# Start-up of the gated attention/MoE block reworked: input loads split at two tiles and redistributed over three DMA queues, layer-norm statistics in two parts, normalised tiles produced one trip earlier in three slots

A Trainium2 kernel in raw Bass, reviewed for correctness before it was run.

## The reference

~~~python
import numpy as np
import jax
import jax.numpy as jnp
def _softmax(x, axis=-1):
    return jax.nn.softmax(x, axis=axis)
def _gelu(x):
    return jax.nn.gelu(x, approximate=True)
def _silu(x):
    return jax.nn.silu(x)
def _sigmoid(x):
    return jax.nn.sigmoid(x)
def _layernorm(x, axis=-1, eps=1e-05):
    m = jnp.mean(x, axis=axis, keepdims=True)
    v = jnp.var(x, axis=axis, keepdims=True)
    return (x - m) / jnp.sqrt(v + eps)
def _scatter_add(tgt, idx, src, axis=0):
    return tgt.at[idx].add(src)
def _segment_sum(src, seg, n):
    return jax.ops.segment_sum(src, seg, n)
kernel_name = 'mk_flamingo_gated_d1_seqx_r8_2be15c'
def setup_inputs(seed: int=0):
    np.random.seed(seed)
    _w = jnp.asarray
    def _rec_inputs():
        import jax
        import jax.numpy as jnp
        _rk = jax.random.key(seed)
        x = -0.0002928 + 1 * jax.random.normal(jax.random.fold_in(_rk, 1), (8, 128, 128), jnp.float32)
        _lenS = 128 - jax.random.randint(jax.random.fold_in(_rk, 7), (8,), 0, max(1, 128 // 4) + 1, jnp.int32)
        _lenS2 = 128 - jax.random.randint(jax.random.fold_in(_rk, 8), (8,), 0, max(1, 128 // 4) + 1, jnp.int32)
        _ctx_1024P = jax.random.normal(jax.random.fold_in(_rk, 11), (8, 16, 128), jnp.float32)
        _ctx_1024c = jax.random.dirichlet(jax.random.fold_in(_rk, 511), 0.3 * jnp.ones((16,), jnp.float32), (8, 128))
        _ctx_1024t = jnp.einsum('bsk,bkd->bsd', _ctx_1024c, _ctx_1024P)
        _ctx_1024t = _ctx_1024t * jax.lax.rsqrt(jnp.mean(jnp.square(_ctx_1024t)) + 1e-12) * 0.953939
        ctx_1024 = -1.39393e-06 + 0.999914 * (_ctx_1024t + 0.3 * jax.random.normal(jax.random.fold_in(_rk, 611), (8, 128, 128), jnp.float32))
        _g = jax.random.normal(jax.random.fold_in(_rk, 9001), (2, 1), jnp.float32)
        _g = jnp.sign(_g) * jnp.maximum(jnp.abs(_g), 1.0) + (_g == 0) * 1.0
        g_xattn = _g[0]
        g_ffn = _g[1]
        return (x, ctx_1024, g_xattn, g_ffn)
    x, ctx_1024, g_xattn, g_ffn = _rec_inputs()
    def _L0_xattn_setup():
        import jax, jax.numpy as jnp
        import numpy as np
        MODEL_DIM = 128
        NUM_HEADS = 16
        HEAD_DIM = MODEL_DIM // NUM_HEADS
        SCALE = HEAD_DIM ** (-0.5)
        key = jax.random.key(seed)
        ks = jax.random.split(key, 8)
        B, LQ, LC = (2, 256, 256)
        std = MODEL_DIM ** (-0.5)
        return {'query': jax.random.normal(ks[0], (B, LQ, MODEL_DIM), jnp.float32), 'context': jax.random.normal(ks[1], (B, LC, MODEL_DIM), jnp.float32), 'Wq': jax.random.normal(ks[2], (MODEL_DIM, MODEL_DIM), jnp.float32) * std, 'bq': jnp.zeros((MODEL_DIM,), jnp.float32), 'Wkv': jax.random.normal(ks[3], (MODEL_DIM, 2 * MODEL_DIM), jnp.float32) * std, 'bkv': jnp.zeros((2 * MODEL_DIM,), jnp.float32), 'Wout': jax.random.normal(ks[4], (MODEL_DIM, MODEL_DIM), jnp.float32) * std, 'bout': jnp.zeros((MODEL_DIM,), jnp.float32)}
    _L0_xattn_all = _L0_xattn_setup()
    _L0_xattn_in = {k: v for k, v in _L0_xattn_all.items() if k in ('Wq', 'bq', 'Wkv', 'bkv', 'Wout', 'bout')}
    del _L0_xattn_all
    def _L0_ffn_setup():
        import jax, jax.numpy as jnp
        import numpy as np
        TOP_K = 2
        EPS = 1e-09
        key = jax.random.key(seed)
        ks = jax.random.split(key, 6)
        B, T, D, H, E = (4, 256, 128, 256, 8)
        x = jax.random.normal(ks[0], (B, T, D), dtype=jnp.float32)
        Wg = jax.random.normal(ks[1], (E, D), dtype=jnp.float32) * 0.02
        W1 = jax.random.normal(ks[2], (E, 2 * H, D), dtype=jnp.float32) * 0.02
        b1 = jax.random.normal(ks[3], (E, 2 * H), dtype=jnp.float32) * 0.02
        Wo = jax.random.normal(ks[4], (D, H), dtype=jnp.float32) * 0.02
        bo = jax.random.normal(ks[5], (D,), dtype=jnp.float32) * 0.02
        return {'x': x, 'Wg': Wg, 'W1': W1, 'b1': b1, 'Wo': Wo, 'bo': bo}
    _L0_ffn_all = _L0_ffn_setup()
    _L0_ffn_in = {k: v for k, v in _L0_ffn_all.items() if k in ('Wg', 'W1', 'b1', 'Wo', 'bo')}
    del _L0_ffn_all
    return {'x': x, 'ctx_1024': ctx_1024, 'g_xattn': g_xattn, 'g_ffn': g_ffn, 'L0_xattn_Wq': _L0_xattn_in['Wq'], 'L0_xattn_bq': _L0_xattn_in['bq'], 'L0_xattn_Wkv': _L0_xattn_in['Wkv'], 'L0_xattn_bkv': _L0_xattn_in['bkv'], 'L0_xattn_Wout': _L0_xattn_in['Wout'], 'L0_xattn_bout': _L0_xattn_in['bout'], 'L0_ffn_Wg': _L0_ffn_in['Wg'], 'L0_ffn_W1': _L0_ffn_in['W1'], 'L0_ffn_b1': _L0_ffn_in['b1'], 'L0_ffn_Wo': _L0_ffn_in['Wo'], 'L0_ffn_bo': _L0_ffn_in['bo']}
def reference(x, ctx_1024, g_xattn, g_ffn, L0_xattn_Wq, L0_xattn_bq, L0_xattn_Wkv, L0_xattn_bkv, L0_xattn_Wout, L0_xattn_bout, L0_ffn_Wg, L0_ffn_W1, L0_ffn_b1, L0_ffn_Wo, L0_ffn_bo):
    import jax
    import jax.numpy as jnp
    def _L0_xattn_ref(query, context, Wq, bq, Wkv, bkv, Wout, bout):
        import jax, jax.numpy as jnp
        import numpy as np
        MODEL_DIM = 128
        NUM_HEADS = 16
        HEAD_DIM = MODEL_DIM // NUM_HEADS
        SCALE = HEAD_DIM ** (-0.5)
        B, LQ, _ = query.shape
        LC = context.shape[1]
        H, D = (NUM_HEADS, HEAD_DIM)
        q = query @ Wq + bq
        kv = context @ Wkv + bkv
        kv = kv.reshape(B, LC, H, D, 2)
        k = jnp.transpose(kv[..., 0], (0, 2, 1, 3))
        v = jnp.transpose(kv[..., 1], (0, 2, 1, 3))
        q = jnp.transpose(q.reshape(B, LQ, H, D), (0, 2, 1, 3))
        scores = jnp.einsum('bhid,bhjd->bhij', q, k) * SCALE
        attn = jax.nn.softmax(scores, axis=-1)
        out = jnp.einsum('bhij,bhjd->bhid', attn, v)
        out = jnp.transpose(out, (0, 2, 1, 3)).reshape(B, LQ, H * D)
        return out @ Wout + bout
    def _L0_ffn_ref(x, Wg, W1, b1, Wo, bo):
        import jax, jax.numpy as jnp
        import numpy as np
        TOP_K = 2
        EPS = 1e-09
        E = Wg.shape[0]
        gate_logits = jnp.einsum('btd,ed->bte', x, Wg)
        gate_scores = jax.nn.softmax(gate_logits, axis=-1)
        topk_val, topk_idx = jax.lax.top_k(gate_scores, TOP_K)
        topk_val = topk_val / (topk_val.sum(axis=-1, keepdims=True) + EPS)
        comb = (jax.nn.one_hot(topk_idx, E, dtype=x.dtype) * topk_val[..., None]).sum(axis=-2)
        out = jnp.zeros_like(x)
        for e in range(E):
            h = jnp.einsum('btd,hd->bth', x, W1[e]) + b1[e]
            a, b = jnp.split(h, 2, axis=-1)
            g = a * jax.nn.sigmoid(b)
            eo = jnp.einsum('bth,dh->btd', g, Wo) + bo
            out = out + eo * comb[..., e:e + 1]
        return out
    x = x + jnp.tanh(g_xattn[0]) * _L0_xattn_ref(_layernorm(x, axis=-1), ctx_1024, L0_xattn_Wq, L0_xattn_bq, L0_xattn_Wkv, L0_xattn_bkv, L0_xattn_Wout, L0_xattn_bout)
    x = x + jnp.tanh(g_ffn[0]) * _L0_ffn_ref(_layernorm(x, axis=-1), L0_ffn_Wg, L0_ffn_W1, L0_ffn_b1, L0_ffn_Wo, L0_ffn_bo)
    return x
_drawn_inputs = setup_inputs
def setup_inputs(seed=0):
    import zlib
    import numpy as np
    out = dict(_drawn_inputs(seed))
    spreads = {'L0_xattn_bq': (0.0, 0.456), 'L0_xattn_bkv': (0.0, 0.1), 'L0_xattn_bout': (0.0, 0.1)}
    factors = {'L0_ffn_Wg': 2.881, 'L0_ffn_b1': 26.724, 'L0_ffn_bo': 2.779}
    for name, (base, spread) in spreads.items():
        noise = np.random.default_rng([zlib.crc32(name.encode()), seed]).standard_normal(out[name].shape)
        drawn = base * np.exp(spread * noise) if base else spread * noise
        out[name] = jnp.asarray(drawn.astype(out[name].dtype))
    for name, factor in factors.items():
        out[name] = (out[name] * factor).astype(out[name].dtype)
    return out
~~~

## The kernel before

This version passed the check below.

~~~python
import concourse.bass as bass
from concourse import mybir
from contextlib import ExitStack
def flamingo_gated_block(nc, x, ctx_in, g_xattn, g_ffn, Wq, bq, Wkv, bkv, Wout, bout, Wg, W1, b1, Wo, bo, out):
    fp32, fp32r, u32 = mybir.dt.float32, mybir.dt.float32r, mybir.dt.uint32
    ALU, ACT, AX = mybir.AluOpType, mybir.ActivationFunctionType, mybir.AxisListType
    T, P, D = x.shape
    NH = 16
    HD = D // NH
    NG = 4
    HG = NH // NG
    GP = P // NG
    SCALE = float(HD) ** -0.5
    NE, H2, _ = W1.shape
    NC = H2 // P
    HH = H2 // 2
    PH = HH // NC
    LN_EPS, TOP_EPS = 1e-5, 1e-9
    RB = 4
    PAIRS = NE // 2
    es = ExitStack()
    with es:
        def sb(name, shape, dt=fp32):
            return es.enter_context(nc.sbuf_tensor(name, shape, dt))
        def sem(name):
            return es.enter_context(nc.semaphore(name))
        xs = sb("xs", [P, T, D])
        cs = sb("cs", [P, T, D])
        wq = sb("wq", [D, D])
        wkv = sb("wkv", [D, 2 * D])
        wout = sb("wout", [D, D])
        wo = sb("wo", [D, HH])
        wg = sb("wg", [NE, D])
        w1 = sb("w1", [P, NE, NC * D])
        b1s = sb("b1s", [P, NE, NC])
        bqk = sb("bqk", [D, 3])
        bvb = sb("bvb", [P, 2 * D])
        boutb = sb("boutb", [P, D])
        bob = sb("bob", [P, D])
        gates = sb("gates", [P, 2])
        ident = sb("ident", [P, P])
        head_mask = sb("head_mask", [P, HG])
        row_mask = sb("row_mask", [P, HG])
        ones_r = sb("ones_r", [P, NG, P], fp32r)
        group_mask = sb("group_mask", [P, NG])
        half_pow = sb("half_pow", [P, T])
        iota8 = sb("iota8", [P, NE])
        tanh_g = sb("tanh_g", [P, 2])
        wqk = sb("wqk", [D, 2, D])
        wv = sb("wv", [D, D])
        wout_t = sb("wout_t", [D, D])
        wo_t = sb("wo_t", [D, HH])
        woT = sb("woT", [P, 2, D])
        wgT = sb("wgT", [D, NE])
        bob_t = sb("bob_t", [P, D])
        stats = sb("stats", [P, T, 6])
        mv = sb("mv", [P, T, 2])
        var_eps = sb("var_eps", [P, T])
        rstd = sb("rstd", [P, T])
        xn = sb("xn", [P, 2, D])
        xcT = sb("xcT", [D, 2, 2 * P])
        qk = sb("qk", [D, 2, 2, P])
        qk_hi = sb("qk_hi", [D, 3, 2, P], fp32r)
        qk_lo = sb("qk_lo", [D, 3, 2, P], fp32r)
        q_hi_m = sb("q_hi_m", [D, 3, HG, P], fp32r)
        q_lo_m = sb("q_lo_m", [D, 3, HG, P], fp32r)
        k_hi_m = sb("k_hi_m", [D, 2, HG, P], fp32r)
        v_pad = sb("v_pad", [P, 3, NH, GP])
        neg_max = sb("neg_max", [P, 2, P])
        max_m = sb("max_m", [P, 2, HG, P], fp32r)
        probs = sb("probs", [P, 2, NG, HG * P])
        o_sb = sb("o_sb", [P, 2, NG, P])
        rden = sb("rden", [P, NH])
        att = sb("att", [P, 2, D])
        attT = sb("attT", [D, 2, P])
        x1 = sb("x1", [P, T, D])
        stats2 = sb("stats2", [P, 2, 6])
        mv2 = sb("mv2", [P, 2, 2])
        var2 = sb("var2", [P, 2])
        rstd2 = sb("rstd2", [P, 2])
        xn2 = sb("xn2", [P, 2, D])
        xn2T = sb("xn2T", [D, 2, P])
        x_hi = sb("x_hi", [D, T, P], fp32r)
        x_lo = sb("x_lo", [D, T, P], fp32r)
        lg = sb("lg", [P, T, NE])
        lmax = sb("lmax", [P, RB])
        lsub = sb("lsub", [P, RB, NE])
        pe8 = sb("pe8", [P, RB, NE])
        psum8 = sb("psum8", [P, RB])
        prec8 = sb("prec8", [P, RB])
        pr8 = sb("pr8", [P, RB, NE])
        top8 = sb("top8", [P, RB, 8])
        idx8 = sb("idx8", [P, RB, 8], u32)
        idxf = sb("idxf", [P, RB, 2])
        s2 = sb("s2", [P, RB])
        r2 = sb("r2", [P, RB])
        w2 = sb("w2", [P, RB, 2])
        eq8 = sb("eq8", [P, 2, RB, NE])
        comb = sb("comb", [P, T, NE])
        scomb = sb("scomb", [P, T])
        wsum = sb("wsum", [P, NE, NC])
        w1b = sb("w1b", [P, NE, NC])
        w1a = sb("w1a", [P, 2, NC * D])
        w_hi = sb("w_hi", [D, NE, H2], fp32r)
        w_lo = sb("w_lo", [D, NE, H2], fp32r)
        sig = sb("sig", [P, 3, 2, HH])
        gl = sb("gl", [P, 4, HH])
        gacc = sb("gacc", [P, 2, HH])
        gsum = sb("gsum", [P, 2, HH])
        gb = sb("gb", [P, HH])
        gT = sb("gT", [P, 2, 2, P])
        y = sb("y", [P, 2, D])
        ps = es.enter_context(nc.psum_tensor("ps", [P, 8, 512], fp32))
        MXB, SCB, PVB, AB, WB, OB = 0, 2, 4, 5, 6, 7
        d_x = [sem(f"d_x{n}") for n in range(2)]
        d_c = [sem(f"d_c{n}") for n in range(2)]
        d_w1 = [sem(f"d_w1_{n}") for n in range(4)]
        d_out = [sem(f"d_out{n}") for n in range(2)]
        d_g, d_wq, d_wkv, d_bqk, d_bv, d_bout, d_wout, d_wo, d_wg, d_bo, d_b1 = [
            sem(n) for n in ("d_g", "d_wq", "d_wkv", "d_bqk", "d_bv", "d_bout", "d_wout", "d_wo", "d_wg", "d_bo",
                             "d_b1")]
        (s_setup, s_AT, s_AP, s_MX, s_mT, s_SC, s_PV, s_OT, s_aT, s_OP, s_XT, s_RT, s_WT, s_FF, s_GT, s_WO) = [
            sem(n) for n in ("s_setup", "s_AT", "s_AP", "s_MX", "s_mT", "s_SC", "s_PV", "s_OT", "s_aT", "s_OP",
                             "s_XT", "s_RT", "s_WT", "s_FF", "s_GT", "s_WO")]
        (a_tanh, a_setup, a_xc, a_hi, a_exp, a_o, a_aT, a_xT, a_lg, a_re, a_wh, a_sig, a_gT) = [
            sem(n) for n in ("a_tanh", "a_setup", "a_xc", "a_hi", "a_exp", "a_o", "a_aT", "a_xT", "a_lg", "a_re",
                             "a_wh", "a_sig", "a_gT")]
        (v_chain, v_masks, v_wqk, v_var, v_xres, v_xn, v_qk, v_v, v_lo, v_max, v_mm, v_at, v_x1, v_var2, v_xn2,
         v_x2, v_sub, v_comb, v_b1, v_wo, v_wl, v_woT, v_ones, v_g, v_gs, v_y) = [
            sem(n) for n in ("v_chain", "v_masks", "v_wqk", "v_var", "v_xres", "v_xn", "v_qk", "v_v", "v_lo",
                             "v_max", "v_mm", "v_at", "v_x1", "v_var2", "v_xn2", "v_x2", "v_sub", "v_comb",
                             "v_b1", "v_wo", "v_wl", "v_woT", "v_ones", "v_g", "v_gs", "v_y")]
        (p_zero, p_ident, p_const, p_rstd, p_km, p_qh, p_ql, p_rstd2, p_wa, p_acc) = [
            sem(n) for n in ("p_zero", "p_ident", "p_const", "p_rstd", "p_km", "p_qh", "p_ql", "p_rstd2", "p_wa",
                             "p_acc")]
        block = es.enter_context(nc.Block())
        def bc(ap, n):
            return ap.unsqueeze(2).to_broadcast([ap.shape[0], ap.shape[1], n])
        def rep(ap, n):
            return ap.unsqueeze(1).to_broadcast([ap.shape[0], n, ap.shape[1]])
        iters = range(-2, T + 2)
        def on(t):
            return 0 <= t < T
        w1_at = {-2: [0, 1, 2], -1: [3, 4, 5], 0: [6], 1: [7]}
        def turned(i):
            return sum(len(w1_at.get(j, [])) for j in range(-2, i + 1))
        @block.sync
        def _(sp):
            xt, ct, h = x.rearrange("t p d -> p t d"), ctx_in.rearrange("t p d -> p t d"), T // 2
            w1t = W1.rearrange("e (p c) d -> p e (c d)", c=NC)
            sp.dma_start(xs[:, 0:h], xt[:, 0:h]).then_inc(d_x[0], 16)
            sp.dma_start(cs[:, 0:h], ct[:, 0:h]).then_inc(d_c[0], 16)
            sp.dma_start(wq[:, :], Wq).then_inc(d_wq, 16)
            sp.dma_start(xs[:, h:T], xt[:, h:T]).then_inc(d_x[1], 16)
            sp.dma_start(cs[:, h:T], ct[:, h:T]).then_inc(d_c[1], 16)
            for n in range(4):
                sp.dma_start(w1[:, 2 * n:2 * n + 2, :], w1t[:, 2 * n:2 * n + 2, :]).then_inc(d_w1[n], 16)
            for t in range(T):
                sp.wait_ge(v_y, t + 1)
                sp.dma_start(out[t], y[:, t % 2, :]).then_inc(d_out[t % 2], 16)
            for n in range(2):
                sp.wait_ge(d_out[n], 16 * (T // 2))
        @block.gpsimd
        def _(pool):
            nc.gpsimd.memset(ident[:, :], 0.0).then_inc(p_zero, 1)
            pool.wait_ge(p_zero, 1)
            nc.gpsimd.affine_select(out=ident[:, :], in_=ident[:, :], compare_op=ALU.not_equal, fill=1.0, base=0,
                                    pattern=[[-1, P]], channel_multiplier=1).then_inc(p_ident, 1)
            nc.gpsimd.memset(half_pow[:, :], -0.5).then_inc(p_const, 1)
            for e in range(NE):
                last = nc.gpsimd.memset(iota8[:, e:e + 1], float(e))
            last.then_inc(p_const, 1)
            nc.gpsimd.memset(v_pad[:, :, :, :], 0.0).then_inc(p_const, 1)
            nc.gpsimd.memset(neg_max[:, :, :], 0.0).then_inc(p_const, 1)
            pool.wait_ge(p_const, 4)
            nc.gpsimd.memset(v_pad[:, :, :, HD:HD + 1], 1.0).then_inc(p_const, 1)
            pool.wait_ge(v_var, 1)
            nc.gpsimd.tensor_tensor(rstd[:, :], var_eps[:, :], half_pow[:, :], ALU.pow).then_inc(p_rstd, 1)
            def biased_w1(e):
                pool.wait_ge(v_b1, e + 1)
                if e >= 2:
                    pool.wait_ge(s_WT, e - 1)
                nc.gpsimd.tensor_tensor(w1a[:, e % 2, :].rearrange("p (c d) -> p c d", c=NC),
                                        w1[:, e, :].rearrange("p (c d) -> p c d", c=NC),
                                        bc(w1b[:, e, :], D), ALU.add).then_inc(p_wa, 1)
            def masked(t):
                hm = bc(head_mask[:, :], P)
                if t == 0:
                    pool.wait_ge(v_masks, 1)
                pool.wait_ge(a_hi, t + 1)
                if t >= 2:
                    pool.wait_ge(s_MX, NG * (t - 1))
                nc.gpsimd.tensor_tensor(k_hi_m[:, t % 2], rep(qk_hi[:, t % 3, 1, :].bitcast(fp32), HG), hm,
                                        ALU.mult).then_inc(p_km, 1)
                if t >= 3:
                    pool.wait_ge(s_SC, NG * (t - 2))
                nc.gpsimd.tensor_tensor(q_hi_m[:, t % 3], rep(qk_hi[:, t % 3, 0, :].bitcast(fp32), HG), hm,
                                        ALU.mult).then_inc(p_qh, 1)
                pool.wait_ge(v_lo, t + 1)
                nc.gpsimd.tensor_tensor(q_lo_m[:, t % 3], rep(qk_lo[:, t % 3, 0, :].bitcast(fp32), HG), hm,
                                        ALU.mult).then_inc(p_ql, 1)
            for i in iters:
                for e in w1_at.get(i, []):
                    biased_w1(e)
                if on(i + 2):
                    masked(i + 2)
                if on(i - 1):
                    t = i - 1
                    pool.wait_ge(v_var2, t + 1)
                    nc.gpsimd.tensor_tensor(rstd2[:, t % 2:t % 2 + 1], var2[:, t % 2:t % 2 + 1],
                                            half_pow[:, 0:1], ALU.pow).then_inc(p_rstd2, 1)
            for t in range(T):
                for e in range(1, NE - 2):
                    pool.wait_ge(v_g, NE * t + e + 1)
                    if e > 1:
                        pool.wait_ge(p_acc, (NE - 3) * t + e - 1)
                    nc.gpsimd.tensor_tensor(gacc[:, t % 2, :], gacc[:, t % 2, :], gl[:, e % 4, :],
                                            ALU.add).then_inc(p_acc, 1)
        @block.scalar
        def _(act):
            act.dma_start(gates[:, 0:1], g_xattn.partition_broadcast(P)).then_inc(d_g, 16)
            act.dma_start(gates[:, 1:2], g_ffn.partition_broadcast(P)).then_inc(d_g, 16)
            act.dma_start(wkv[:, :], Wkv).then_inc(d_wkv, 16)
            act.dma_start(bqk[:, 0:1], bq.unsqueeze(1)).then_inc(d_bqk, 16)
            act.dma_start(bqk[:, 1:3], bkv.rearrange("(d two) -> d two", two=2)).then_inc(d_bqk, 16)
            act.dma_start(bvb[:, :], bkv.partition_broadcast(P)).then_inc(d_bv, 16)
            act.dma_start(boutb[:, :], bout.partition_broadcast(P)).then_inc(d_bout, 16)
            act.dma_start(wout[:, :], Wout).then_inc(d_wout, 16)
            act.dma_start(b1s[:, :, :], b1.rearrange("e (p c) -> p e c", c=NC)).then_inc(d_b1, 16)
            act.dma_start(wo[:, :], Wo).then_inc(d_wo, 16)
            act.dma_start(wg[:, :], Wg).then_inc(d_wg, 16)
            act.dma_start(bob[:, :], bo.partition_broadcast(P)).then_inc(d_bo, 16)
            act.wait_ge(d_g, 32)
            nc.scalar.activation(tanh_g[:, :], gates[:, :], ACT.Tanh).then_inc(a_tanh, 1)
            def exp(t, g):
                act.wait_ge(s_SC, NG * t + g + 1)
                if t >= 2:
                    act.wait_ge(s_PV, NG * (t - 2) + g + 1)
                nc.scalar.activation(probs[:, t % 2, g, :], ps[:, SCB + g % 2, :], ACT.Exp).then_inc(a_exp, 1)
            for i in iters:
                if on(i + 2):
                    t = i + 2
                    act.wait_ge(s_AT, t + 1)
                    if t >= 2:
                        act.wait_ge(s_AP, t - 1)
                    nc.scalar.copy(xcT[:, t % 2, :], ps[:, AB, 0:2 * P]).then_inc(a_xc, 1)
                if on(i):
                    exp(i, 0)
                    exp(i, 1)
                if on(i + 2):
                    act.wait_ge(v_qk, t + 1)
                    if t >= 3:
                        act.wait_ge(s_SC, NG * (t - 2))
                        act.wait_ge(p_ql, t - 2)
                    nc.scalar.copy(qk_hi[:, t % 3, :, :], qk[:, t % 2, :, :]).then_inc(a_hi, 1)
                if on(i - 1):
                    t = i - 1
                    act.wait_ge(s_aT, t + 1)
                    if t >= 2:
                        act.wait_ge(s_OP, t - 1)
                    nc.scalar.copy(attT[:, t % 2, :], ps[:, OB, 0:P]).then_inc(a_aT, 1)
                if on(i):
                    exp(i, 2)
                for e in w1_at.get(i, []):
                    act.wait_ge(s_WT, e + 1)
                    nc.scalar.copy(w_hi[:, e, :], ps[:, WB, :]).then_inc(a_wh, 1)
                if on(i):
                    exp(i, 3)
                if on(i - 2):
                    t = i - 2
                    act.wait_ge(s_XT, t + 1)
                    if t >= 2:
                        act.wait_ge(s_RT, t - 1)
                        act.wait_ge(v_x2, t - 1)
                    nc.scalar.copy(xn2T[:, t % 2, :], ps[:, OB, 0:P]).then_inc(a_xT, 1)
                    act.wait_ge(s_RT, t + 1)
                    nc.scalar.copy(lg[:, t, :], ps[:, OB, 0:NE]).then_inc(a_lg, 1)
                    if t % RB == RB - 1:
                        b = t // RB
                        act.wait_ge(v_sub, b + 1)
                        nc.scalar.activation(pe8[:, :, :], lsub[:, :, :], ACT.Exp).then_inc(a_re, 1)
                if on(i):
                    act.wait_ge(s_PV, NG * (i + 1))
                    if i >= 2:
                        act.wait_ge(s_OT, i - 1)
                    nc.scalar.copy(o_sb[:, i % 2, :, :], ps[:, PVB, :]).then_inc(a_o, 1)
            def hidden_out(t):
                act.wait_ge(s_GT, t + 1)
                if t >= 2:
                    act.wait_ge(s_WO, t - 1)
                nc.scalar.copy(gT[:, t % 2, :, :], ps[:, 6, 0:2 * P]).then_inc(a_gT, 1)
            for t in range(T):
                for j in range(PAIRS):
                    n = PAIRS * t + j
                    act.wait_ge(s_FF, n + 1)
                    if n >= 3:
                        act.wait_ge(v_g, 2 * (n - 2))
                    b = 2 * (n % 3)
                    nc.scalar.activation(
                        sig[:, n % 3, :, :].rearrange("p e (c h) -> p e c h", c=NC),
                        ps[:, b:b + 2, :].rearrange("p e (c h) -> p e c h", c=NC)[:, :, :, PH:P],
                        ACT.Sigmoid).then_inc(a_sig, 1)
                    if j == 1 and t >= 1:
                        hidden_out(t - 1)
            hidden_out(T - 1)
        @block.vector
        def _(dve):
            chain = [0]
            def link(ins):
                chain[0] += 1
                ins.then_inc(v_chain, 1)
                dve.wait_ge(v_chain, chain[0])
            for t in range(T):
                if t % (T // 2) == 0:
                    dve.wait_ge(d_x[t // (T // 2)], 16)
                last = nc.vector.bn_stats(stats[:, t, :], xs[:, t, :])
            link(last)
            for t in range(T):
                last = nc.vector.bn_aggr(mv[:, t, :], stats[:, t, :])
            link(last)
            nc.vector.tensor_scalar(var_eps[:, :], mv[:, :, 1], LN_EPS, None, ALU.add).then_inc(v_var, 1)
            dve.wait_ge(p_ident, 1)
            nc.vector.tensor_reduce(head_mask[:, :], ident[:, :].rearrange("p (g r d) -> p r g d", g=NG, r=HG),
                                    AX.XY, ALU.add)
            nc.vector.tensor_reduce(row_mask[:, :], ident[:, :].rearrange("p (g c) -> p c g", g=NG)[:, 0:HG, :],
                                    AX.X, ALU.add).then_inc(v_masks, 1)
            link(nc.vector.tensor_reduce(group_mask[:, :], ident[:, :].rearrange("p (g c) -> p g c", g=NG),
                                         AX.X, ALU.add))
            nc.vector.tensor_copy(ones_r[:, :, :], bc(group_mask[:, :], P)).then_inc(v_ones, 1)
            dve.wait_ge(d_wq, 16)
            nc.vector.tensor_scalar(wqk[:, 0, :], wq[:, :], SCALE, None, ALU.mult)
            dve.wait_ge(d_wkv, 16)
            kv = wkv[:, :].rearrange("p (d two) -> p two d", two=2)
            nc.vector.tensor_copy(wqk[:, 1, :], kv[:, 0, :])
            dve.wait_ge(d_bqk, 32)
            nc.vector.tensor_scalar(bqk[:, 0:1], bqk[:, 0:1], SCALE, None, ALU.mult)
            nc.vector.tensor_copy(wv[:, :], kv[:, 1, :]).then_inc(v_wqk, 1)
            def row_sums(e):
                dve.wait_ge(d_w1[e // 2], 16)
                link(nc.vector.tensor_reduce(wsum[:, e, :], w1[:, e, :].rearrange("p (c d) -> p c d", c=NC),
                                             AX.X, ALU.add))
                if e == 0:
                    dve.wait_ge(d_b1, 16)
                link(nc.vector.tensor_tensor(w1b[:, e, :], b1s[:, e, :], wsum[:, e, :], ALU.subtract))
                nc.vector.tensor_scalar(w1b[:, e, :], w1b[:, e, :], 1.0 / D, None, ALU.mult).then_inc(v_b1, 1)
            def normalized(t):
                if t == 0:
                    dve.wait_ge(p_rstd, 1)
                if t >= 2:
                    dve.wait_ge(s_AT, t - 1)
                nc.vector.tensor_scalar(xn[:, t % 2, :], xs[:, t, :], mv[:, t, 0:1], rstd[:, t:t + 1],
                                        ALU.subtract, ALU.mult).then_inc(v_xn, 1)
            def maxima(t, g):
                dve.wait_ge(s_MX, NG * t + g + 1)
                if g == 0 and t >= 2:
                    dve.wait_ge(s_mT, t - 1)
                if g == 0 and t == 0:
                    dve.wait_ge(p_const, 4)
                nc.vector.tensor_reduce(neg_max[:, t % 2, GP * g:GP * g + HG],
                                        ps[:, MXB + g % 2, :].rearrange("p (r j) -> p r j", r=HG),
                                        AX.X, ALU.max, negate=True).then_inc(v_max, 1)
            def router(b):
                t0 = RB * b
                L = lg[:, t0:t0 + RB, :]
                dve.wait_ge(a_lg, t0 + RB)
                link(nc.vector.tensor_reduce(lmax[:, :], L, AX.X, ALU.max))
                if b:
                    dve.wait_ge(a_re, b)
                nc.vector.tensor_tensor(lsub[:, :, :], L, bc(lmax[:, :], NE), ALU.subtract).then_inc(v_sub, 1)
                dve.wait_ge(a_re, b + 1)
                link(nc.vector.tensor_reduce(psum8[:, :], pe8[:, :, :], AX.X, ALU.add))
                link(nc.vector.reciprocal(prec8[:, :], psum8[:, :]))
                link(nc.vector.tensor_tensor(pr8[:, :, :], pe8[:, :, :], bc(prec8[:, :], NE), ALU.mult))
                for k in range(RB):
                    last = nc.vector.max(top8[:, k, :], pr8[:, k, :])
                link(last)
                for k in range(RB):
                    last = nc.vector.max_index(idx8[:, k, :], top8[:, k, :], pr8[:, k, :])
                nc.vector.tensor_tensor(s2[:, :], top8[:, :, 0], top8[:, :, 1], ALU.add)
                link(last)
                link(nc.vector.tensor_copy(idxf[:, :, :], idx8[:, :, 0:2]))
                link(nc.vector.tensor_scalar(s2[:, :], s2[:, :], TOP_EPS, None, ALU.add))
                link(nc.vector.reciprocal(r2[:, :], s2[:, :]))
                link(nc.vector.tensor_tensor(w2[:, :, :], top8[:, :, 0:2], bc(r2[:, :], 2), ALU.mult))
                for k in range(2):
                    last = nc.vector.tensor_tensor(eq8[:, k, :, :], rep(iota8[:, :], RB), bc(idxf[:, :, k], NE),
                                                   ALU.is_equal)
                link(last)
                for k in range(2):
                    last = nc.vector.tensor_tensor(eq8[:, k, :, :], eq8[:, k, :, :], bc(w2[:, :, k], NE), ALU.mult)
                link(last)
                nc.vector.tensor_tensor(comb[:, t0:t0 + RB, :], eq8[:, 0, :, :], eq8[:, 1, :, :], ALU.add)
                link(nc.vector.tensor_tensor(scomb[:, t0:t0 + RB], w2[:, :, 0], w2[:, :, 1], ALU.add))
                for t in range(t0, t0 + RB):
                    last = nc.vector.scalar_tensor_tensor(x1[:, t, :], bob_t[:, :], scomb[:, t:t + 1], x1[:, t, :],
                                                          ALU.mult, ALU.add)
                link(last)
            normalized(0)
            for e in w1_at[-2]:
                row_sums(e)
            dve.wait_ge(a_tanh, 1)
            dve.wait_ge(d_bout, 16)
            dve.wait_ge(d_wo, 16)
            nc.vector.tensor_scalar(wo_t[:, :].rearrange("d (c p) -> d c p", c=NC),
                                    wo[:, :].rearrange("d (p c) -> d c p", c=NC),
                                    tanh_g[:, 1:2], None, ALU.mult).then_inc(v_wo, 1)
            link(nc.vector.tensor_scalar(boutb[:, :], boutb[:, :], tanh_g[:, 0:1], None, ALU.mult))
            for i in iters:
                if i == 0:
                    link(nc.vector.tensor_tensor(x1[:, :, :], xs[:, :, :], rep(boutb[:, :], T), ALU.add))
                    dve.wait_ge(d_wout, 16)
                    nc.vector.tensor_scalar(wout_t[:, :], wout[:, :], tanh_g[:, 0:1], None, ALU.mult)
                    dve.wait_ge(d_bo, 16)
                    nc.vector.tensor_scalar(bob_t[:, :], bob[:, :], tanh_g[:, 1:2], None, ALU.mult).then_inc(v_xres, 1)
                if i == -1:
                    dve.wait_ge(s_setup, 1)
                    nc.vector.tensor_copy(woT[:, :, :], ps[:, MXB, 0:2 * P].rearrange("p (k d) -> p k d", k=2))
                    nc.vector.tensor_copy(wgT[:, :], ps[:, MXB, 2 * P:2 * P + NE]).then_inc(v_woT, 1)
                if on(i + 1):
                    maxima(i + 1, 0)
                    maxima(i + 1, 1)
                if on(i - 1):
                    t = i - 1
                    dve.wait_ge(s_OT, t + 1)
                    o = ps[:, OB, :].rearrange("p (h c) -> p h c", c=GP)
                    if t >= 2:
                        dve.wait_ge(s_aT, t - 1)
                    link(nc.vector.reciprocal(rden[:, :], o[:, :, HD]))
                    nc.vector.tensor_tensor(att[:, t % 2, :].rearrange("p (h c) -> p h c", c=HD), o[:, :, 0:HD],
                                            bc(rden[:, :], HD), ALU.mult).then_inc(v_at, 1)
                if on(i + 2):
                    t = i + 2
                    dve.wait_ge(s_AP, t + 1)
                    nc.vector.tensor_tensor(qk[:, t % 2, :, :], ps[:, AB, 0:2 * P].rearrange("p (k d) -> p k d", k=2),
                                            bc(bqk[:, 0:2], P), ALU.add).then_inc(v_qk, 1)
                    if t == 0:
                        dve.wait_ge(d_bv, 16)
                        dve.wait_ge(p_const, 5)
                    if t >= 3:
                        dve.wait_ge(s_PV, NG * (t - 2))
                    nc.vector.tensor_tensor(v_pad[:, t % 3, :, 0:HD],
                                            ps[:, AB, 2 * P:3 * P].rearrange("p (h c) -> p h c", c=HD),
                                            bvb[:, :].rearrange("p (h c two) -> p h c two", c=HD, two=2)[:, :, :, 1],
                                            ALU.add).then_inc(v_v, 1)
                if on(i + 1):
                    maxima(i + 1, 2)
                if on(i + 2):
                    t = i + 2
                    dve.wait_ge(a_hi, t + 1)
                    if t >= 3:
                        dve.wait_ge(s_SC, NG * (t - 2))
                        dve.wait_ge(p_ql, t - 2)
                    nc.vector.tensor_tensor(qk_lo[:, t % 3, :, :], qk[:, t % 2, :, :],
                                            qk_hi[:, t % 3, :, :].bitcast(fp32), ALU.subtract).then_inc(v_lo, 1)
                if on(i + 1):
                    maxima(i + 1, 3)
                if on(i - 1):
                    t = i - 1
                    dve.wait_ge(s_OP, t + 1)
                    ins = nc.vector.tensor_tensor(x1[:, t, :], ps[:, OB, 0:D], x1[:, t, :], ALU.add)
                    ins.then_inc(v_x1, 1)
                    dve.wait_ge(v_x1, t + 1)
                    link(nc.vector.bn_stats(stats2[:, t % 2, :], x1[:, t, :]))
                    link(nc.vector.bn_aggr(mv2[:, t % 2, :], stats2[:, t % 2, :]))
                    nc.vector.tensor_scalar(var2[:, t % 2:t % 2 + 1], mv2[:, t % 2, 1:2], LN_EPS, None,
                                            ALU.add).then_inc(v_var2, 1)
                for e in w1_at.get(i, []):
                    dve.wait_ge(a_wh, e + 1)
                    nc.vector.tensor_tensor(w_lo[:, e, :], ps[:, WB, :], w_hi[:, e, :].bitcast(fp32),
                                            ALU.subtract).then_inc(v_wl, 1)
                if on(i + 1):
                    t = i + 1
                    dve.wait_ge(s_mT, t + 1)
                    if t >= 2:
                        dve.wait_ge(s_SC, NG * (t - 1))
                    nc.vector.tensor_tensor(max_m[:, t % 2, :, :], rep(ps[:, WB, 0:P], HG), bc(row_mask[:, :], P),
                                            ALU.mult).then_inc(v_mm, 1)
                for e in w1_at.get(i + 1, []):
                    row_sums(e)
                if on(i + 3):
                    normalized(i + 3)
                if on(i - 1):
                    t = i - 1
                    dve.wait_ge(p_rstd2, t + 1)
                    if t >= 2:
                        dve.wait_ge(s_XT, t - 1)
                    nc.vector.tensor_scalar(xn2[:, t % 2, :], x1[:, t, :], mv2[:, t % 2, 0:1],
                                            rstd2[:, t % 2:t % 2 + 1], ALU.subtract, ALU.mult).then_inc(v_xn2, 1)
                if on(i - 2):
                    t = i - 2
                    dve.wait_ge(a_xT, t + 1)
                    link(nc.vector.tensor_scalar(x_hi[:, t, :], xn2T[:, t % 2, :], 1.0, None, ALU.add))
                    nc.vector.scalar_tensor_tensor(x_lo[:, t, :], xn2T[:, t % 2, :], 1.0,
                                                   x_hi[:, t, :].bitcast(fp32), ALU.add,
                                                   ALU.subtract).then_inc(v_x2, 1)
                    if t % RB == RB - 1:
                        router(t // RB)
            def result(t):
                dve.wait_ge(s_WO, t + 1)
                if t >= 2:
                    dve.wait_ge(d_out[t % 2], 16 * (t // 2))
                nc.vector.tensor_tensor(y[:, t % 2, :], ps[:, 7, 0:D], x1[:, t, :], ALU.add).then_inc(v_y, 1)
            for t in range(T):
                for e in range(NE):
                    n = PAIRS * t + e // 2
                    if e % 2 == 0:
                        dve.wait_ge(a_sig, n + 1)
                    if e == 0:
                        dst = gacc[:, t % 2, :]
                        if t >= 2:
                            dve.wait_ge(v_gs, t - 1)
                    else:
                        dst = gl[:, e % 4, :]
                        if e == 1 and t >= 1:
                            dve.wait_ge(p_acc, (NE - 3) * t)
                        if e >= 5:
                            dve.wait_ge(p_acc, (NE - 3) * t + e - 4)
                    h4 = ps[:, 2 * (n % 3) + e % 2, :].rearrange("p (c h) -> p c h", c=NC)
                    nc.vector.scalar_tensor_tensor(
                        dst.rearrange("p (c h) -> p c h", c=NC), h4[:, :, 0:PH], comb[:, t, e:e + 1],
                        sig[:, n % 3, e % 2, :].rearrange("p (c h) -> p c h", c=NC),
                        ALU.mult, ALU.mult).then_inc(v_g, 1)
                dve.wait_ge(v_g, NE * (t + 1))
                link(nc.vector.tensor_tensor(gb[:, :], gl[:, (NE - 2) % 4, :], gl[:, (NE - 1) % 4, :], ALU.add))
                dve.wait_ge(p_acc, (NE - 3) * (t + 1))
                if t >= 2:
                    dve.wait_ge(s_GT, t - 1)
                nc.vector.tensor_tensor(gsum[:, t % 2, :], gb[:, :], gacc[:, t % 2, :], ALU.add).then_inc(v_gs, 1)
                if t >= 1:
                    result(t - 1)
            result(T - 1)
        @block.tensor
        def _(pe):
            mm = nc.tensor.matmul
            pe.wait_ge(v_wo, 1)
            pe.wait_ge(p_ident, 1)
            for k in range(2):
                nc.tensor.transpose(ps[:, MXB, k * D:(k + 1) * D], wo_t[:, k * P:(k + 1) * P], ident[:, :])
            pe.wait_ge(d_wg, 16)
            nc.tensor.transpose(ps[:, MXB, 2 * P:2 * P + NE], wg[:, :], ident[0:NE, 0:NE]).then_inc(s_setup, 1)
            def max_scores(t, g):
                n = NG * t + g
                if g == 0:
                    pe.wait_ge(p_km, t + 1)
                    if t == 0:
                        pe.wait_ge(v_ones, 1)
                        pe.wait_ge(v_woT, 1)
                if n >= 2:
                    pe.wait_ge(v_max, n - 1)
                r = slice(GP * g, GP * (g + 1))
                mm(ps[:, MXB + g % 2, :], qk_hi[r, t % 3, 0, :], k_hi_m[r, t % 2, :, :], start=True,
                   stop=True).then_inc(s_MX, 1)
            def scores(t, g):
                n = NG * t + g
                if n >= 2:
                    pe.wait_ge(a_exp, n - 1)
                if g == 0:
                    pe.wait_ge(p_ql, t + 1)
                r = slice(GP * g, GP * (g + 1))
                o = ps[:, SCB + g % 2, :]
                mm(o, qk_hi[r, t % 3, 1, :], q_hi_m[r, t % 3, :, :], start=True, stop=False)
                mm(o, qk_hi[r, t % 3, 1, :], q_lo_m[r, t % 3, :, :], start=False, stop=False)
                mm(o, qk_lo[r, t % 3, 1, :], q_hi_m[r, t % 3, :, :], start=False, stop=False)
                if g == 0:
                    pe.wait_ge(v_mm, t + 1)
                mm(o, ones_r[:, g, :], max_m[:, t % 2, :, :], start=False, stop=True).then_inc(s_SC, 1)
            def weighted(t, g):
                pe.wait_ge(a_exp, NG * t + g + 1)
                if g == 0 and t >= 1:
                    pe.wait_ge(a_o, t)
                for r in range(HG):
                    last = mm(ps[GP * r:GP * (r + 1), PVB, P * g:P * (g + 1)], v_pad[:, t % 3, HG * g + r, :],
                              probs[:, t % 2, g, P * r:P * (r + 1)], start=True, stop=True)
                last.then_inc(s_PV, 1)
            for i in iters:
                if on(i + 2):
                    t = i + 2
                    pe.wait_ge(v_xn, t + 1)
                    if t % (T // 2) == 0:
                        pe.wait_ge(d_c[t // (T // 2)], 16)
                    if t >= 1:
                        pe.wait_ge(v_v, t)
                    nc.tensor.transpose(ps[:, AB, 0:P], xn[:, t % 2, :], ident[:, :])
                    nc.tensor.transpose(ps[:, AB, P:2 * P], cs[:, t, :], ident[:, :]).then_inc(s_AT, 1)
                if on(i):
                    scores(i, 0)
                if on(i + 1):
                    max_scores(i + 1, 0)
                    max_scores(i + 1, 1)
                if on(i - 1):
                    t = i - 1
                    pe.wait_ge(a_o, t + 1)
                    if t >= 2:
                        pe.wait_ge(a_lg, t - 1)
                    for g in range(NG):
                        last = nc.tensor.transpose(ps[:, OB, P * g:P * (g + 1)], o_sb[:, t % 2, g, :], ident[:, :])
                    last.then_inc(s_OT, 1)
                if on(i):
                    scores(i, 1)
                    weighted(i, 0)
                if on(i + 2):
                    t = i + 2
                    pe.wait_ge(a_xc, t + 1)
                    if t == 0:
                        pe.wait_ge(v_wqk, 1)
                    xT, cT = xcT[:, t % 2, 0:P], xcT[:, t % 2, P:2 * P]
                    mm(ps[:, AB, 0:P], wqk[:, 0, :], xT, start=True, stop=True)
                    mm(ps[:, AB, P:2 * P], wqk[:, 1, :], cT, start=True, stop=True)
                    mm(ps[:, AB, 2 * P:3 * P], cT, wv[:, :], start=True, stop=True).then_inc(s_AP, 1)
                if on(i + 1):
                    max_scores(i + 1, 2)
                if on(i - 1):
                    t = i - 1
                    pe.wait_ge(v_at, t + 1)
                    nc.tensor.transpose(ps[:, OB, 0:P], att[:, t % 2, :], ident[:, :]).then_inc(s_aT, 1)
                if on(i):
                    scores(i, 2)
                    weighted(i, 1)
                if on(i + 1):
                    max_scores(i + 1, 3)
                if on(i - 1):
                    t = i - 1
                    pe.wait_ge(a_aT, t + 1)
                    if t == 0:
                        pe.wait_ge(v_xres, 1)
                    mm(ps[:, OB, 0:D], attT[:, t % 2, :], wout_t[:, :], start=True, stop=True).then_inc(s_OP, 1)
                for e in w1_at.get(i, []):
                    pe.wait_ge(p_wa, e + 1)
                    if e >= 1:
                        pe.wait_ge(v_wl, e)
                    if i >= 0:
                        pe.wait_ge(v_mm, i + 1)
                    for c in range(NC):
                        last = nc.tensor.transpose(ps[:, WB, P * c:P * (c + 1)], w1a[:, e % 2, D * c:D * (c + 1)],
                                                   ident[:, :])
                    last.then_inc(s_WT, 1)
                if on(i):
                    scores(i, 3)
                    weighted(i, 2)
                if on(i - 2):
                    t = i - 2
                    if on(i - 1):
                        pe.wait_ge(v_x1, i)
                    if t >= 1:
                        pe.wait_ge(a_lg, t)
                    pe.wait_ge(v_xn2, t + 1)
                    nc.tensor.transpose(ps[:, OB, 0:P], xn2[:, t % 2, :], ident[:, :]).then_inc(s_XT, 1)
                if on(i + 1):
                    t = i + 1
                    pe.wait_ge(v_max, NG * (t + 1))
                    pe.wait_ge(v_wl, turned(i))
                    if t >= 1:
                        pe.wait_ge(v_mm, t)
                    nc.tensor.transpose(ps[:, WB, 0:P], neg_max[:, t % 2, :], ident[:, :]).then_inc(s_mT, 1)
                if on(i - 2):
                    pe.wait_ge(a_xT, i - 1)
                    mm(ps[:, OB, 0:NE], xn2T[:, i % 2, :], wgT[:, :], start=True, stop=True).then_inc(s_RT, 1)
                if on(i):
                    weighted(i, 3)
            def down(t):
                pe.wait_ge(a_gT, t + 1)
                if t >= 1:
                    pe.wait_ge(v_y, t)
                for k in range(2):
                    last = mm(ps[:, 7, 0:D], gT[:, t % 2, k, :], woT[:, k, :], start=(k == 0), stop=(k == 1))
                last.then_inc(s_WO, 1)
            def turn(t):
                pe.wait_ge(v_gs, t + 1)
                if t >= 1:
                    pe.wait_ge(a_gT, t)
                for k in range(2):
                    last = nc.tensor.transpose(ps[:, 6, P * k:P * (k + 1)], gsum[:, t % 2, P * k:P * (k + 1)],
                                               ident[:, :])
                last.then_inc(s_GT, 1)
            for t in range(T):
                pe.wait_ge(v_x2, t + 1)
                for j in range(PAIRS):
                    n = PAIRS * t + j
                    if n >= 3:
                        pe.wait_ge(v_g, 2 * (n - 2))
                    for e in (2 * j, 2 * j + 1):
                        o = ps[:, 2 * (n % 3) + e % 2, :]
                        mm(o, x_hi[:, t, :], w_hi[:, e, :], start=True, stop=False)
                        mm(o, x_hi[:, t, :], w_lo[:, e, :], start=False, stop=False)
                        last = mm(o, x_lo[:, t, :], w_hi[:, e, :], start=False, stop=True)
                    last.then_inc(s_FF, 1)
                    if t >= 1 and j == 1:
                        turn(t - 1)
                    if t >= 1 and j == 2:
                        down(t - 1)
            turn(T - 1)
            down(T - 1)
_INS = ["x", "ctx_1024", "g_xattn", "g_ffn", "L0_xattn_Wq", "L0_xattn_bq", "L0_xattn_Wkv", "L0_xattn_bkv",
        "L0_xattn_Wout", "L0_xattn_bout", "L0_ffn_Wg", "L0_ffn_W1", "L0_ffn_b1", "L0_ffn_Wo", "L0_ffn_bo"]
def kernel(**inputs):
    import numpy as np
    import concourse.bacc as bacc
    from concourse.bass_utils import run_bass_kernel_spmd
    nc = bacc.Bacc("TRN2", target_bir_lowering=False, num_devices=1)
    arrays, args = {}, []
    for name in _INS:
        a = np.ascontiguousarray(inputs[name])
        arrays[f"in_{name}"] = a
        args.append(nc.dram_tensor(f"in_{name}", a.shape, mybir.dt.from_np(a.dtype), kind="ExternalInput").ap())
    shape = inputs["x"].shape
    out = nc.dram_tensor("out", shape, mybir.dt.float32, kind="ExternalOutput").ap()
    flamingo_gated_block(nc, *args, out)
    r = run_bass_kernel_spmd(nc, [arrays], core_ids=[0])
    return r.results[0]["out"]
~~~

## The change

The change shortens the start of the kernel. Only the first `T0 = 2` tiles of `x` and the context are loaded first, their layer-norm statistics are finished on their own, and the other six tiles follow while the weights are prepared. The loads are spread over the SP, ACT and Pool queues in the order in which the engines need them. `xn` gets a third slot, so that the vector engine can normalise a tile one trip further ahead of the tensor engine.

~~~diff
--- before.py
+++ after.py
@@ -15,8 +15,9 @@
     NC = H2 // P
     HH = H2 // 2
     PH = HH // NC
     LN_EPS, TOP_EPS = 1e-5, 1e-9
+    T0 = 2
     RB = 4
     PAIRS = NE // 2
     es = ExitStack()
     with es:
@@ -56,9 +57,9 @@
         stats = sb("stats", [P, T, 6])
         mv = sb("mv", [P, T, 2])
         var_eps = sb("var_eps", [P, T])
         rstd = sb("rstd", [P, T])
-        xn = sb("xn", [P, 2, D])
+        xn = sb("xn", [P, 3, D])
         xcT = sb("xcT", [D, 2, 2 * P])
         qk = sb("qk", [D, 2, 2, P])
         qk_hi = sb("qk_hi", [D, 3, 2, P], fp32r)
         qk_lo = sb("qk_lo", [D, 3, 2, P], fp32r)
@@ -145,16 +146,16 @@
         def turned(i):
             return sum(len(w1_at.get(j, [])) for j in range(-2, i + 1))
         @block.sync
         def _(sp):
-            xt, ct, h = x.rearrange("t p d -> p t d"), ctx_in.rearrange("t p d -> p t d"), T // 2
+            xt = x.rearrange("t p d -> p t d")
             w1t = W1.rearrange("e (p c) d -> p e (c d)", c=NC)
-            sp.dma_start(xs[:, 0:h], xt[:, 0:h]).then_inc(d_x[0], 16)
-            sp.dma_start(cs[:, 0:h], ct[:, 0:h]).then_inc(d_c[0], 16)
+            sp.dma_start(xs[:, 0:T0], xt[:, 0:T0]).then_inc(d_x[0], 16)
             sp.dma_start(wq[:, :], Wq).then_inc(d_wq, 16)
-            sp.dma_start(xs[:, h:T], xt[:, h:T]).then_inc(d_x[1], 16)
-            sp.dma_start(cs[:, h:T], ct[:, h:T]).then_inc(d_c[1], 16)
-            for n in range(4):
+            sp.dma_start(bvb[:, :], bkv.partition_broadcast(P)).then_inc(d_bv, 16)
+            sp.dma_start(w1[:, 0:2, :], w1t[:, 0:2, :]).then_inc(d_w1[0], 16)
+            sp.dma_start(xs[:, T0:T], xt[:, T0:T]).then_inc(d_x[1], 16)
+            for n in range(1, 4):
                 sp.dma_start(w1[:, 2 * n:2 * n + 2, :], w1t[:, 2 * n:2 * n + 2, :]).then_inc(d_w1[n], 16)
             for t in range(T):
                 sp.wait_ge(v_y, t + 1)
                 sp.dma_start(out[t], y[:, t % 2, :]).then_inc(d_out[t % 2], 16)
@@ -162,8 +163,10 @@
                 sp.wait_ge(d_out[n], 16 * (T // 2))
         @block.gpsimd
         def _(pool):
             nc.gpsimd.memset(ident[:, :], 0.0).then_inc(p_zero, 1)
+            pool.dma_start(gates[:, 0:1], g_xattn.partition_broadcast(P)).then_inc(d_g, 16)
+            pool.dma_start(gates[:, 1:2], g_ffn.partition_broadcast(P)).then_inc(d_g, 16)
             pool.wait_ge(p_zero, 1)
             nc.gpsimd.affine_select(out=ident[:, :], in_=ident[:, :], compare_op=ALU.not_equal, fill=1.0, base=0,
                                     pattern=[[-1, P]], channel_multiplier=1).then_inc(p_ident, 1)
             nc.gpsimd.memset(half_pow[:, :], -0.5).then_inc(p_const, 1)
@@ -173,10 +176,17 @@
             nc.gpsimd.memset(v_pad[:, :, :, :], 0.0).then_inc(p_const, 1)
             nc.gpsimd.memset(neg_max[:, :, :], 0.0).then_inc(p_const, 1)
             pool.wait_ge(p_const, 4)
             nc.gpsimd.memset(v_pad[:, :, :, HD:HD + 1], 1.0).then_inc(p_const, 1)
+            pool.dma_start(wo[:, :], Wo).then_inc(d_wo, 16)
+            pool.dma_start(wg[:, :], Wg).then_inc(d_wg, 16)
             pool.wait_ge(v_var, 1)
-            nc.gpsimd.tensor_tensor(rstd[:, :], var_eps[:, :], half_pow[:, :], ALU.pow).then_inc(p_rstd, 1)
+            nc.gpsimd.tensor_tensor(rstd[:, 0:T0], var_eps[:, 0:T0], half_pow[:, 0:T0], ALU.pow).then_inc(p_rstd, 1)
+            pool.dma_start(boutb[:, :], bout.partition_broadcast(P)).then_inc(d_bout, 16)
+            pool.dma_start(wout[:, :], Wout).then_inc(d_wout, 16)
+            pool.dma_start(bob[:, :], bo.partition_broadcast(P)).then_inc(d_bo, 16)
+            pool.wait_ge(v_var, 2)
+            nc.gpsimd.tensor_tensor(rstd[:, T0:T], var_eps[:, T0:T], half_pow[:, T0:T], ALU.pow).then_inc(p_rstd, 1)
             def biased_w1(e):
                 pool.wait_ge(v_b1, e + 1)
                 if e >= 2:
                     pool.wait_ge(s_WT, e - 1)
@@ -217,20 +227,15 @@
                     nc.gpsimd.tensor_tensor(gacc[:, t % 2, :], gacc[:, t % 2, :], gl[:, e % 4, :],
                                             ALU.add).then_inc(p_acc, 1)
         @block.scalar
         def _(act):
-            act.dma_start(gates[:, 0:1], g_xattn.partition_broadcast(P)).then_inc(d_g, 16)
-            act.dma_start(gates[:, 1:2], g_ffn.partition_broadcast(P)).then_inc(d_g, 16)
+            ct = ctx_in.rearrange("t p d -> p t d")
+            act.dma_start(cs[:, 0:T0], ct[:, 0:T0]).then_inc(d_c[0], 16)
             act.dma_start(wkv[:, :], Wkv).then_inc(d_wkv, 16)
             act.dma_start(bqk[:, 0:1], bq.unsqueeze(1)).then_inc(d_bqk, 16)
             act.dma_start(bqk[:, 1:3], bkv.rearrange("(d two) -> d two", two=2)).then_inc(d_bqk, 16)
-            act.dma_start(bvb[:, :], bkv.partition_broadcast(P)).then_inc(d_bv, 16)
-            act.dma_start(boutb[:, :], bout.partition_broadcast(P)).then_inc(d_bout, 16)
-            act.dma_start(wout[:, :], Wout).then_inc(d_wout, 16)
             act.dma_start(b1s[:, :, :], b1.rearrange("e (p c) -> p e c", c=NC)).then_inc(d_b1, 16)
-            act.dma_start(wo[:, :], Wo).then_inc(d_wo, 16)
-            act.dma_start(wg[:, :], Wg).then_inc(d_wg, 16)
-            act.dma_start(bob[:, :], bo.partition_broadcast(P)).then_inc(d_bo, 16)
+            act.dma_start(cs[:, T0:T], ct[:, T0:T]).then_inc(d_c[1], 16)
             act.wait_ge(d_g, 32)
             nc.scalar.activation(tanh_g[:, :], gates[:, :], ACT.Tanh).then_inc(a_tanh, 1)
             def exp(t, g):
                 act.wait_ge(s_SC, NG * t + g + 1)
@@ -309,17 +314,19 @@
             def link(ins):
                 chain[0] += 1
                 ins.then_inc(v_chain, 1)
                 dve.wait_ge(v_chain, chain[0])
-            for t in range(T):
-                if t % (T // 2) == 0:
-                    dve.wait_ge(d_x[t // (T // 2)], 16)
-                last = nc.vector.bn_stats(stats[:, t, :], xs[:, t, :])
-            link(last)
-            for t in range(T):
-                last = nc.vector.bn_aggr(mv[:, t, :], stats[:, t, :])
-            link(last)
-            nc.vector.tensor_scalar(var_eps[:, :], mv[:, :, 1], LN_EPS, None, ALU.add).then_inc(v_var, 1)
+            def statistics(n, tiles):
+                dve.wait_ge(d_x[n], 16)
+                for t in tiles:
+                    last = nc.vector.bn_stats(stats[:, t, :], xs[:, t, :])
+                link(last)
+                for t in tiles:
+                    last = nc.vector.bn_aggr(mv[:, t, :], stats[:, t, :])
+                link(last)
+                nc.vector.tensor_scalar(var_eps[:, tiles[0]:tiles[-1] + 1], mv[:, tiles[0]:tiles[-1] + 1, 1],
+                                        LN_EPS, None, ALU.add).then_inc(v_var, 1)
+            statistics(0, range(0, T0))
             dve.wait_ge(p_ident, 1)
             nc.vector.tensor_reduce(head_mask[:, :], ident[:, :].rearrange("p (g r d) -> p r g d", g=NG, r=HG),
                                     AX.XY, ALU.add)
             nc.vector.tensor_reduce(row_mask[:, :], ident[:, :].rearrange("p (g c) -> p c g", g=NG)[:, 0:HG, :],
@@ -343,13 +350,13 @@
                     dve.wait_ge(d_b1, 16)
                 link(nc.vector.tensor_tensor(w1b[:, e, :], b1s[:, e, :], wsum[:, e, :], ALU.subtract))
                 nc.vector.tensor_scalar(w1b[:, e, :], w1b[:, e, :], 1.0 / D, None, ALU.mult).then_inc(v_b1, 1)
             def normalized(t):
-                if t == 0:
-                    dve.wait_ge(p_rstd, 1)
-                if t >= 2:
-                    dve.wait_ge(s_AT, t - 1)
-                nc.vector.tensor_scalar(xn[:, t % 2, :], xs[:, t, :], mv[:, t, 0:1], rstd[:, t:t + 1],
+                if t in (0, T0):
+                    dve.wait_ge(p_rstd, 1 + (t == T0))
+                if t >= 3:
+                    dve.wait_ge(s_AT, t - 2)
+                nc.vector.tensor_scalar(xn[:, t % 3, :], xs[:, t, :], mv[:, t, 0:1], rstd[:, t:t + 1],
                                         ALU.subtract, ALU.mult).then_inc(v_xn, 1)
             def maxima(t, g):
                 dve.wait_ge(s_MX, NG * t + g + 1)
                 if g == 0 and t >= 2:
@@ -395,9 +402,13 @@
                     last = nc.vector.scalar_tensor_tensor(x1[:, t, :], bob_t[:, :], scomb[:, t:t + 1], x1[:, t, :],
                                                           ALU.mult, ALU.add)
                 link(last)
             normalized(0)
-            for e in w1_at[-2]:
+            for e in w1_at[-2][0:2]:
+                row_sums(e)
+            statistics(1, range(T0, T))
+            normalized(1)
+            for e in w1_at[-2][2:]:
                 row_sums(e)
             dve.wait_ge(a_tanh, 1)
             dve.wait_ge(d_bout, 16)
             dve.wait_ge(d_wo, 16)
@@ -476,10 +487,10 @@
                     nc.vector.tensor_tensor(max_m[:, t % 2, :, :], rep(ps[:, WB, 0:P], HG), bc(row_mask[:, :], P),
                                             ALU.mult).then_inc(v_mm, 1)
                 for e in w1_at.get(i + 1, []):
                     row_sums(e)
-                if on(i + 3):
-                    normalized(i + 3)
+                if on(i + 4):
+                    normalized(i + 4)
                 if on(i - 1):
                     t = i - 1
                     dve.wait_ge(p_rstd2, t + 1)
                     if t >= 2:
@@ -575,13 +586,13 @@
             for i in iters:
                 if on(i + 2):
                     t = i + 2
                     pe.wait_ge(v_xn, t + 1)
-                    if t % (T // 2) == 0:
-                        pe.wait_ge(d_c[t // (T // 2)], 16)
+                    if t in (0, T0):
+                        pe.wait_ge(d_c[t == T0], 16)
                     if t >= 1:
                         pe.wait_ge(v_v, t)
-                    nc.tensor.transpose(ps[:, AB, 0:P], xn[:, t % 2, :], ident[:, :])
+                    nc.tensor.transpose(ps[:, AB, 0:P], xn[:, t % 3, :], ident[:, :])
                     nc.tensor.transpose(ps[:, AB, P:2 * P], cs[:, t, :], ident[:, :]).then_inc(s_AT, 1)
                 if on(i):
                     scores(i, 0)
                 if on(i + 1):
~~~

## The check

The check is the build for the chip, then a run in the instruction-level simulator with its race detector on. The run must end, and the outputs must be finite and agree with the reference within bounds. The ways it can end:

A. it passes
B. a data race: two accesses to the same memory (SBUF, PSUM or DRAM) that nothing orders, a PSUM bank conflict among them
C. a semaphore race: a wait that different increments can meet, or an increment or clear that is not ordered with a wait and can change what the wait sees
D. deadlock or hang: instructions wait on each other for ever, whether the build finds the cycle, the simulator stops, or the run times out
E. NaN or inf turns up in an output or on the way
F. wrong values: finite, but they differ from the reference by more than the check allows
G. a read of memory that was never written or still holds another tile's data, or an access out of bounds
H. the build refuses the kernel: no space, an operand or instruction that the hardware rules do not allow, or a check of the builder such as low-precision accumulation
I. the chip stops the program with an error

## The review, before the run

**`xn` rotation.** DVE writes `xn[:, t % 3, :]` and PE transposes `xn[:, t % 3, :]`, so the indices agree. Slot `t % 3` was last read by the transpose of tile t-3, which brings `s_AT` to t-2. `if t >= 3: dve.wait_ge(s_AT, t - 2)` is exactly that value. Tiles 0 and 1 are normalised before the loop. Trips i = -2..3 do `normalized(i + 4)`, which is tiles 2..7. That makes eight `v_xn` increments in order, against PE waits of 1..8.

**Ordering that `v_xn` used to give as a by-product (least trusted place).** Before, `v_xn >= i+3` at the top of PE trip i also proved that DVE had nearly finished trip i-1. Now it proves only trip i-2, so every PE access that leaned on it has to be checked again.
- The sharpest case is OB at PE trip 2. The `o_sb` transposes of tile 1 overwrite the bank that DVE reads in `x1[:, t, :], ps[:, OB, 0:D]` for tile 0 during DVE trip 1.
- No `v_x1` wait has run on PE by then, because `on(i - 2)` is false in trip 1. The `a_lg` wait also needs t >= 2.
- `scores(2, 0)` comes first in PE trip 2 and does `pe.wait_ge(v_mm, 3)`. The third `max_m` is written in DVE trip 1, after the `x1` add. The order holds.
- The `w1b` outputs of `row_sums` reach Pool through `v_b1`.
- Only the AB transposes and three matmuls precede that wait. AB is covered by `v_v >= t` and the earlier `a_xc` wait, SCB by `a_exp`, and the operands by `p_ql`.
- Trips -2 and -1 have no scores. Their AB, WB and MXB accesses carry `v_v`, `v_wl`, `v_woT` and `p_km` directly.
- ACT's `xcT` copy runs before `exp(i, 0)` and depends only on `s_AT` and `s_AP`. ACT regains the old knowledge through `s_SC`.

**DVE's knowledge of PE.** In trip i, `normalized(i + 4)` waits `s_AT >= i+2`, the same value as before. Trip 4 loses the wait, but that trip already waits `s_AP >= 7`.

**Split statistics.** `statistics(0, …)` waits `d_x[0]` and raises `v_var` to 1. `statistics(1, …)` waits `d_x[1]` and raises it to 2. Pool waits 1, writes `rstd[:, 0:T0]`, waits 2, then writes `rstd[:, T0:T]`. Tile 0 waits `p_rstd >= 1` and tile 2 waits `p_rstd >= 2`; tile 1 uses the first part. While Pool writes columns 2..7, DVE may read column 1, but the bytes are disjoint. The `link` calls still separate stats, aggregate and `var_eps`. `half_pow` is covered by `p_const >= 4`.

**Deadlock.** Pool blocks on `v_var >= 2` before `biased_w1`. Before `statistics(1)`, DVE needs `d_x[0]`, `p_ident`, `d_wq`, `d_wkv`, `d_bqk` 32, `p_rstd` 1, `d_w1[0]` and `d_b1`. None of these depends on Pool work behind that wait. SP and ACT issue all their loads before any wait. `d_bout` comes from a Pool DMA issued after `v_var` 1, which DVE has already produced. PE's first wait, `v_wo`, follows in turn.

**DMA counts.** Each load semaphore is raised from one queue only. `d_g` still gets 2 × 16 against a wait of 32, and waiting for full counts is the completion rule on the Trainium skill's page "DMA: Bandwidth & Descriptors". The moved loads are plain fp32 copies or broadcasts, without cast or transpose, so the Pool queue can take them.

**Other loads.** `d_w1[0..3]` each occur once, and `row_sums` still runs e = 0, 1, 2 in order, which keeps `v_b1` right. `d_c[t == T0]` selects index 0 at tile 0 and 1 at tile 2. `x1` reads all of `xs` after both `d_x` waits. `bvb`, `wout`, `bob`, `wg` and `wo` keep their consumer waits.

**Space, numerics.** `xn` grows by 512 bytes per partition; the total is roughly 170 KiB, within the usable space. The arithmetic is unchanged.

Chances: A 0.91, B 0.035, C 0.01, D 0.015, E 0.003, F 0.007, G 0.005, H 0.01, I 0.005.

Forecast: A

## The result

The version passed the check.

## Which parts matter

Each of these was run through the same check:

- the change without its part at lines 149 to 166 (from `xt, ct, h = x.rearrange("t p d -> p t d"), ctx_in.rearrange("t p d -> `) of the kernel before: failed with a data race ("RaceCondition: Single-core race (core 0) / WRITE(cs) without proper synchronization with prior op WRITE(cs) that updates d_c0 to 16, but this WRITE only waited on d_c0 >= 0. Both are SDMA packets (numbered per (queue, engine) ring, over the whole run, in the order their producers registered them): prior is packets on HWDGE queue of Activation (qActDynamicHW) engines 0,1,2,3,4,5,6,7,8,9,10,11,12,13,14,15 (#0 on engine 0); current is packets on HWDGE queue of SP (qSPDynamicHW) engines 0,1,2,3,4,5,6,7,8,9,10,11,12,13,14,15 (#1 on engine 0): different DMA qu")

## Why

**What the run with a part left out shows.** Moving a load takes two edits: it leaves one queue and joins another. With the changes at lines 149 to 166 of the kernel before left out, SP kept its old loads. These include `sp.dma_start(cs[:, 0:h], ct[:, 0:h]).then_inc(d_c[0], 16)`. ACT had already gained `act.dma_start(cs[:, 0:T0], ct[:, 0:T0]).then_inc(d_c[0], 16)`.

Two queues then wrote the first tiles of `cs`. The tool reported "WRITE(cs) without proper synchronization with prior op WRITE(cs) that updates d_c0 to 16". In the full change every destination slice is written by one load and every load semaphore is raised from one queue, so no such pair exists.

**The new split point.** `d_c` is waited on only by PE, through `if t in (0, T0)` and `pe.wait_ge(d_c[t == T0], 16)`. Tile 2 is the first tile of the second load, and it now waits for index 1. Had the old `T // 2` stayed there, PE would have transposed `cs` tiles 2 and 3 with nothing ordering them after the second load (not run). The `xs` loads have the same structure: `statistics(n, tiles)` begins with `dve.wait_ge(d_x[n], 16)`, over the tiles that load `n` brings.

**The two-part `rstd`.** Pool writes columns 0 and 1 after `v_var` reaches 1, and columns 2 to 7 after it reaches 2. Tile 0 waits for `p_rstd` 1 and tile 2 for `p_rstd` 2. Tile 1 reads a column of the first part, so it may run beside the second write.

**No cycle.** In code order, Pool stands at `pool.wait_ge(v_var, 2)` before any `biased_w1`. DVE reaches `statistics(1, range(T0, T))` before its loop, after `row_sums` of 0 and 1. Up to there DVE waits on Pool only for `p_ident` and the first `p_rstd`, which Pool has already passed. The loads it needs come from SP and ACT before those engines' first waits.

Had `statistics(1, …)` stood in the loop after `dve.wait_ge(a_wh, e + 1)`, there would have been a cycle (not run). DVE would wait for ACT, ACT for PE's transposes, PE for `p_wa`, and Pool for `v_var`.

**`xn`.** Writer and reader both use `t % 3`, and `dve.wait_ge(s_AT, t - 2)` covers the slot's last reader, tile t-3. Earlier in the same trip DVE also waits `s_AP >= i + 3`, which PE raises after transposing tile i+2. By the code, slot reuse is therefore covered twice. A modulus changed on one side only would have made PE transpose a slot that does not hold its tile, for tiles 2 to 5 (not run).

**Order once implied by `v_xn`.** Tile i+2 used to be normalised in DVE trip i-1, so PE's wait on it at the top of trip i also covered the earlier DVE work of that trip. It now covers one trip less. In PE trip 2 the `o_sb` transposes overwrite OB, which DVE reads in the `x1` add of tile 0, in DVE trip 1.

Before those transposes, `scores(2, 0)` waits `v_mm` 3. That count comes from `max_m` in DVE trip 1, after DVE itself has waited `v_x1` 1.

**What the evidence does not settle.** The pass covers all of this together. No run removed the third slot, the split statistics or the `v_mm` wait, so those explanations rest on reading. Whether the start became faster is not shown.

## On a chip

No chip run is shown, so the simulator pass leaves open how the new load order behaves on hardware. The Trainium skill's page "SBUF — State Buffer" says that descriptors for Pool-queue DMAs cannot be written while the Vector engine holds the shared port pair. The loads moved there may therefore start later than planned, which concerns time and not the order that the semaphores give.

## The review in hindsight

The forecast was right. The step that carried most weight was to ask what `v_xn` had proved besides the tile being ready: "Now it proves only trip i-2, so every PE access that leaned on it has to be checked again." It then closed the OB case with the `v_mm` wait in `scores(2, 0)`.

The run with a part left out concerns a different place. The review's line "Each load semaphore is raised from one queue only" is a property that the code of that run loses for `d_c[0]`, while the tool itself reports the doubled write of `cs`. The review stated it for the full change, though it spoke of semaphores and did not state the single writer of each destination.

One thing could have been sharper. The review calls the `s_AT` wait exact, but does not note that DVE's `s_AP` wait in the same trip already covers the slot. The conclusion is the same.

## What to carry to other kernels

When loads move between queues, list each destination slice with its one load and its one semaphore after the change; a load left behind on the old queue is a second writer, and the run above shows it as a data race. When a load is split at a new point, move every consumer's wait to the same point. When a producer runs further ahead, ask what else its semaphore used to prove, and find another wait for each access that relied on it.
